# A change to a kernel

A Trainium2 kernel in raw Bass. Each change is traced through the code before it is run; then its result is given, and at the end why.

## The inputs

From the reference program:

~~~python
kernel_name = 'mk_gnn_ffn_d1_gnn_r8_68f33d'
~~~

The reference program's inputs, by name, type and shape:

~~~text
x: float32 [6250, 256]
src: int32 [106250]
dst: int32 [106250]
edge_weight: float32 [106250]
L0_gnn_W: float32 [256, 256]
L0_gnn_a1: float32 [256, 1]
L0_gnn_a2: float32 [256, 1]
L0_ffn_W_fx: float32 [256, 512]
L0_ffn_b_fx: float32 [512]
L0_ffn_W_x: float32 [256, 512]
L0_ffn_b_x: float32 [512]
L0_ffn_W_slice: float32 [64, 64]
L0_ffn_b_slice: float32 [64]
L0_ffn_W_q: float32 [64, 64]
L0_ffn_W_k: float32 [64, 64]
L0_ffn_W_v: float32 [64, 64]
L0_ffn_W_out: float32 [512, 256]
L0_ffn_b_out: float32 [256]
L0_ffn_temperature: float32 [1, 8, 1, 1]
~~~

## The kernel

This version passes the check below. Parts that the changes do not touch are left out, as marked.

~~~python
import numpy as np
from contextlib import ExitStack
import concourse.bass as bass
from concourse import mybir
F32 = mybir.dt.float32
BF16 = mybir.dt.bfloat16
I32 = mybir.dt.int32
U8 = mybir.dt.uint8
ALU = mybir.AluOpType
ACT = mybir.ActivationFunctionType
AX = mybir.AxisListType
P = 128
N = 6250
F = 256
E = 106250
NB = -(-N // P)
TAIL = N - (NB - 1) * P
ECOL = E // P
EREST = E - ECOL * P
EC = 832
TQ = 19
T = NB * TQ
OV = -(-(E // P + NB) // 2) * 2
PB = TQ * P + P
LL = NB * PB + OV * P + (EC - ECOL) * P
GC = 32
HC = GC // 2
NG = EC // GC
GS = GC + 1
VB = 2 * NB
G0 = 2
assert NG % 2 == 0 and (NG - G0) * 2 == NB - 1
UG = (5, 10, 15, TQ)
BF = 5
AH = 9
H = 8
G = 64
D = 64
HG = H * G
NP2 = H // 2
GW = F + 1
U = 8
Q = 7
assert NB % Q == 0
EPS = 1e-5
SCALE = float(D) ** -0.5
ds = bass.ds
class Chain:
    def __init__(self, eng, sem):
        self.eng, self.sem, self.n, self.loop, self.per = eng, sem, 0, 0, 0
    def __call__(self, ins):
        ins.then_inc(self.sem, 1)
        self.n += 1
        self.eng.wait_ge(self.sem, self.loop + self.n)
        return self
    def enter(self, i, first, per):
        self.loop = (i - first) * per
    def leave(self, count, per):
        self.loop = 0
        self.n += (count - 1) * per
def build(nc, x, src, dst, ew, W, a1, a2, W_fx, b_fx, W_x, b_x, W_slice, b_slice, W_q, W_k, W_v,
          W_out, b_out, temp, out, gtab, srt, ovs):
    with ExitStack() as ctx:
        def sb(name, shape, dt=F32):
            return ctx.enter_context(nc.sbuf_tensor(name, shape, dt))
        def sem(name):
            return ctx.enter_context(nc.semaphore(name))
        bank = [ctx.enter_context(nc.psum_tensor(f"bank{i}", [P, 512], F32)) for i in range(8)]
        res = sb("res", [P, NB, F])
        big = sb("big", [P, 4 * NB * P])
        swt = big[:, :].rearrange("p (c n) -> p c n", c=4)
        accf = big[:, 0:NB * GW]
        srec = sb("srec", [P, 2, T])
        rows_t = sb("rows", [P, TQ * GW])
        rows = rows_t[:, :].rearrange("p (u w) -> p u w", w=GW)
        S_t = sb("S", [P, TQ * P])
        S = S_t[:, :].rearrange("p (u r) -> p u r", r=P)
        class Carve:
            def __init__(self, t, at, end):
                self.t, self.at, self.end = t, at, end
            def __call__(self, n, dt=F32):
                v = self.t[:, self.at:self.at + n]
                self.at += n
                assert self.at <= self.end
                return v if dt == F32 else v.bitcast(dt)
        carve = Carve(big, NB * GW, 4 * NB * P)
        rowi = carve(EC, I32)
        coli = carve(EC, I32)
        ewf = carve(EC)
        packf = carve(EC)
        hif = carve(EC)
        hib = carve(EC // 2, BF16)
        rankf = carve(EC)
        slotf = carve(EC)
        scan = carve(EC)
        sloti = carve(EC, I32)
        tmpi = carve(EC, I32)
        zeros = carve(LL // P)
        cnt, ntf, ctf, base = carve(NB), carve(NB), carve(NB), carve(NB)
        nti = carve(NB, I32)
        first = carve(NB)
        limit = carve(NB)
        jump = carve(NB)
        st6 = carve(6 * NB).rearrange("p (b s) -> p b s", s=6)
        mean = carve(NB)
        var, lnv, rstd, nmr, nwt = carve(NB), carve(NB), carve(NB), carve(NB), carve(NB)
        carve = Carve(rows_t, 0, TQ * GW)
        mask = carve(EC // 4, U8)
        onesb = carve(EC // 2, BF16)
        lower = carve(P)
        lowerb = carve(P // 2, BF16)
        iotab = carve(P // 2, BF16)
        iota1 = carve(P)
        carve = Carve(big, 0, NB * GW)
        hot_s = [carve(HC * P).rearrange("p (j s) -> p j s", s=P) for k in range(2)]
        hot_v = [carve(HC * VB).rearrange("p (j v b) -> p j v b", v=2, b=NB) for k in range(2)]
        GSB = -(-NB * GS // 2)
        flags = [carve(GSB, BF16)[:, 0:NB * GS] for k in range(2)]
        flags3 = [t.rearrange("p (b j) -> p b j", j=GS) for t in flags]
        reset = carve(GSB, BF16)[:, 0:NB * GS]
        run = carve(GSB, BF16)[:, 0:NB * GS]
        run3 = run.rearrange("p (b j) -> p b j", j=GS)
        prod = carve(NB * GC // 2, BF16).rearrange("p (b j) -> p b j", j=GC)
        cntp = [carve(NB, BF16) for k in range(2)]
        runs = [carve(P)[0:VB, :] for k in range(2)]
        firstc = carve(1)
        over = carve(1)
        oneb = carve(1, BF16)[:, 0:1]
        carve = Carve(rows_t, 0, TQ * GW)
        offi = carve(OV, I32)
        iota_t = carve(OV)
        ge = carve(OV)
        orec = carve(2)
        oreci = carve(1, I32)
        oidx = carve(1, I32)
        olo = carve(2, I32)
        olof = carve(1)
        orow = carve(GW)
        oS = carve(P)
        carve = Carve(S_t, 0, TQ * P)
        Wg = carve(2 * GW).rearrange("p (k w) -> p k w", k=2)
        Gt = carve(2 * GW).rearrange("p (k w) -> p k w", k=2)
        a2b = carve(F)
        xn1 = carve(2 * F).rearrange("p (k f) -> p k f", k=2)
        xT1 = carve(2 * F).rearrange("p (k f) -> p k f", k=2)
        carve = Carve(rows_t, 0, TQ * GW)
        Wfx = carve(2 * HG).rearrange("p (k n) -> p k n", k=2)
        Wo = carve(NP2 * F).rearrange("p (c f) -> p c f", f=F)
        Pm = carve(NP2 * F).rearrange("p (c f) -> p c f", f=F)
        bfx = carve(HG)[0:1, :]
        nbT = carve(HG)[0:1, :]
        bob = carve(F)[0:G, :]
        W3 = carve(3 * P).rearrange("p (i n) -> p i n", n=P)
        carve = Carve(S_t, 0, TQ * P)
        stg = carve(2 * HG).rearrange("p (k n) -> p k n", k=2)
        ot = carve(2 * F).rearrange("p (k f) -> p k f", k=2)
        iota = sb("iota", [P, P])
        iotap = sb("iotap", [P, 1])
        ident = sb("ident", [P, P])
        ones = sb("ones", [P, P])
        valid = sb("valid", [P, NB])
        padf = sb("padf", [P, 1])
        a1b = sb("a1b", [P, F])
        Wxs = sb("Wxs", [P, 2, HG])
        bxs = sb("bxs", [1, HG])
        zrow = sb("zrow", [1, P])
        Ws2 = sb("Ws2", [P, P])
        tb = sb("tb", [P, H])
        bsr = sb("bsr", [1, G])
        bxc = sb("bxc", [P, NP2])
        Wxr = srec[:, :, :].rearrange("p t k -> p (t k)")[:, 0:1024].rearrange("p (k m f) -> p k m f", k=2, m=2)
        WxT = rows_t[:, 2048:2048 + 1024].rearrange("p (c f) -> p c f", f=F)
        novi = sb("novi", [1, 1], I32)
        slowi = sb("slowi", [1, 1], I32)
        idx = sb("idx", [VB, 2], I32)
        ctcol = sb("ctcol", [NB, 1])
        part = sb("part", [P, Q])
        sm = sb("sm", [P, 2, 4])
        hm = sb("hm", [P, 3, H])
        RI, ZD, ZA, EX, LG, LD, VA, LV, RS, NW, NM = range(11)
        bc = sb("bc", [P, 11])
        bst = sb("bst", [P, 6])
        bmv = sb("bmv", [P, 2])
        def col(n):
            return bc[:, n:n + 1]
        ring_s = sb("ring_s", [P, 2, U], I32)
        ring_r = sb("ring_r", [P, 2, U])
        ring_i = sb("ring_i", [P, 2, TQ], I32)
        loi = sb("loi", [P, TQ], I32)
        pki = sb("pki", [P, TQ], I32)
        lof = sb("lof", [P, 2, TQ])
        ovr = sb("ovr", [P, 2, GW])
        ag = sb("ag", [P, GW])
        xn = sb("xn", [P, F])
        xT = sb("xT", [P, F])
        pos = sb("pos", [P, F])
        neg = sb("neg", [P, F])
        lg = sb("lg", [P, HG])
        sw = sb("sw", [P, HG])
        def pairs(t, n=P):
            return t.rearrange("p (c n) -> p c n", n=n)
        MnT = S_t[:, 0:2 * HG].rearrange("p (k n) -> p k n", k=2)
        Mn = S_t[:, 2 * HG:4 * HG].rearrange("p (c f) -> p c f", f=F)
        tokc = pairs(S_t[:, 4 * HG:4 * HG + F], G)
        srf = srec[:, :, :].rearrange("p k t -> p (k t)")
        tokd = pairs(srf[:, 0:HG])
        qd = pairs(srf[:, HG:2 * HG])
        vd = pairs(srf[:, 2 * HG:3 * HG])
        kc = pairs(pos[:, :], G)
        ad = pairs(Wxs[:, 0, :])
        aT = pairs(Wxs[:, 1, :])
        oT = pairs(lg[:, :])
        al = pairs(sw[:, 0:F], G)
        nrm = sb("nrm", [P, 3, NP2])
        s_const = sem("s_const")
        s_tick = sem("s_tick")
        s_clear = sem("s_clear")
        s_zero = sem("s_zero")
        s_edge = sem("s_edge")
        s_zdma = sem("s_zdma")
        s_x = sem("s_x")
        s_w = sem("s_w")
        s_dve = sem("s_dve")
        s_act = sem("s_act")
        s_cnt = sem("s_cnt")
        s_pre = sem("s_pre")
        s_ctc = sem("s_ctc")
        s_slot = sem("s_slot")
        s_stage = sem("s_stage")
        s_scat = [sem(f"s_scat{k}") for k in range(2)]
        s_pack = sem("s_pack")
        s_flag = sem("s_flag")
        s_base = sem("s_base")
        s_bs = sem("s_bs")
        s_cp = sem("s_cp")
        s_tot = sem("s_tot")
        s_idx0 = sem("s_idx0")
        s_hs = sem("s_hs")
        s_hv = sem("s_hv")
        s_put = sem("s_put")
        s_out = sem("s_out")
        s_run = sem("s_run")
        s_long = sem("s_long")
        s_longt = sem("s_longt")
        s_slow = sem("s_slow")
        s_gen = sem("s_gen")
        s_srec0 = sem("s_srec0")
        s_srec1 = sem("s_srec1")
        s_free = sem("s_free")
        s_ti = sem("s_ti")
        s_ge = sem("s_ge")
        s_gs = sem("s_gs")
        s_nov = sem("s_nov")
        s_off = sem("s_off")
        s_orec = sem("s_orec")
        s_oidx = sem("s_oidx")
        s_orow = sem("s_orow")
        s_oS = sem("s_oS")
        s_oseg = sem("s_oseg")
        s_oadd = sem("s_oadd")
        s_ovd = sem("s_ovd")
        s_ovs = sem("s_ovs")
        s_ov = [sem(f"s_ov{k}") for k in range(2)]
        s_ev = sem("s_ev")
        s_wxt = sem("s_wxt")
        s_wxc = sem("s_wxc")
        s_wxs = sem("s_wxs")
        s_wxd = sem("s_wxd")
        s_var = sem("s_var")
        s_rs0 = sem("s_rs0")
        s_rs = sem("s_rs")
        s_xn = sem("s_xn")
        s_xt = sem("s_xt")
        s_xc = sem("s_xc")
        s_gm = sem("s_gm")
        s_gx = sem("s_gx")
        s_gt = sem("s_gt")
        s_gd = [sem(f"s_gd{k}") for k in range(2)]
        s_idx = sem("s_idx")
        s_row = [sem(f"s_row{u}") for u in range(TQ)]
        s_S = sem("s_S")
        s_seg = sem("s_seg")
        s_rel = sem("s_rel")
        s_ex = sem("s_ex")
        s_x1 = sem("s_x1")
        s_w3z = sem("s_w3z")
        s_w3 = sem("s_w3")
        s_z1 = sem("s_z1")
        s_l1 = sem("s_l1")
        s_l2 = sem("s_l2")
        s_zs = sem("s_zs")
        s_mz = sem("s_mz")
        s_lm = sem("s_lm")
        s_ls = sem("s_ls")
        s_le = sem("s_le")
        s_sw = sem("s_sw")
        s_wt = sem("s_wt")
        s_wc = sem("s_wc")
        s_M = sem("s_M")
        s_mid = sem("s_mid")
        s_mic = sem("s_mic")
        s_mia = sem("s_mia")
        s_wl = sem("s_wl")
        s_o = sem("s_o")
        s_os = sem("s_os")
        s_od = [sem(f"s_od{k}") for k in range(2)]
        wloads = []
        for k in range(2):
            wloads += [(Wg[:, k, 0:F], W[k * P:(k + 1) * P, :]),
                       (Wxr[:, k, :, :], W_x[k * P:(k + 1) * P, :].rearrange("p (m f) -> p m f", m=2)),
                       (Ws2[k * G:(k + 1) * G, k * G:(k + 1) * G], W_slice)]
        wloads += [(a1b[:, :], a1.rearrange("f o -> (f o)").partition_broadcast(P)),
                   (a2b, a2.rearrange("f o -> (f o)").partition_broadcast(P)),
                   (tb[:, :], temp.rearrange("a h b c -> (a h b c)").partition_broadcast(P)),
                   (bsr[:, :], b_slice.rearrange("(o n) -> o n", o=1))]
        wloads += [(bxc[:, c:c + 1], b_x[c * P:(c + 1) * P].rearrange("(p o) -> p o", o=1)) for c in range(NP2)]
        late = [(Wfx[:, k, :], W_fx[k * P:(k + 1) * P, :]) for k in range(2)]
        late += [(Wo[:, c, :], W_out[c * P:(c + 1) * P, :]) for c in range(NP2)]
        late += [(bfx, b_fx.rearrange("(o n) -> o n", o=1)), (bob, b_out.partition_broadcast(G))]
        for i, w in enumerate((W_q, W_k, W_v)):
            late += [(W3[k * G:(k + 1) * G, i, k * G:(k + 1) * G], w) for k in range(2)]
        LAST = NB - 1
        block = ctx.enter_context(nc.Block())
        @block.sync
        def _(sp):
            sp.wait_ge(s_clear, 1)
            for t, a in ((rowi, src), (coli, dst), (ewf, ew)):
                sp.dma_start(t[:, 0:ECOL], a[0:P * ECOL].rearrange("(p j) -> p j", p=P)).then_inc(s_edge, 16)
                sp.dma_start(t[0:EREST, ECOL:ECOL + 1],
                             a[P * ECOL:E].rearrange("(p j) -> p j", j=1)).then_inc(s_edge, 16)
            sp.wait_ge(s_clear, 3)
            sp.wait_ge(s_zero, 1)
# ... lines 333 to 339 left out
            def store_g(b, k):
                sp.wait_ge(s_gt, b + 1)
                sp.dma_start(gtab[ds(b * P, P), :], Gt[:, k, :]).then_inc(s_gd[k], 16)
# ... lines 343 to 354 left out
            def lists(lo, hi, sem):
                for k in range(2):
                    sp.dma_start(srec[:, k, lo * TQ:hi * TQ].rearrange("p (b t) -> p b t", t=TQ),
                                 srt[k * LL + lo * PB:k * LL + hi * PB, :].rearrange("(b q) o -> b (q o)", q=PB)[:, 0:TQ * P]
                                 .rearrange("b (p t) -> p b t", t=TQ)).then_inc(sem, 16)
# ... lines 360 to 372 left out
            def load_ov(b, k, start=False):
                if not start:
                    sp.wait_ge(s_ev, b - 1)
                sp.dma_start(ovr[:, k, :], ovs[:, ds(b, 1), :].rearrange("p o w -> p (o w)")).then_inc(s_ov[k], 16)
# ... lines 377 to 390 left out
            def store_o(b, k, n=P):
                sp.wait_ge(s_os, b + 1)
                sp.dma_start(out[ds(b * P, n), :], ot[0:n, k, :]).then_inc(s_od[k], 16)
# ... lines 394 to 400 left out
        def _(pool):
            pool.iota(iota[:, :], pattern=[[1, P]], base=0, channel_multiplier=0,
                      allow_small_or_imprecise_dtypes=True).then_inc(s_const, 1)
            pool.iota(iotap[:, :], pattern=[[1, 1]], base=0, channel_multiplier=1,
                      allow_small_or_imprecise_dtypes=True).then_inc(s_const, 1)
            pool.iota(slotf[:, ECOL:EC], pattern=[[P, EC - ECOL]], base=NB * PB + OV * P, channel_multiplier=1,
                      allow_small_or_imprecise_dtypes=True).then_inc(s_const, 1)
            pool.iota(firstc[0:VB, :], pattern=[[1, 1]], base=0, channel_multiplier=PB,
# ... lines 409 to 412 left out
            def values(g, k):
                pool.wait_ge(s_flag, g + 1)
                for h in range(2):
                    if not (isinstance(g, int) and g == 0):
                        pool.wait_ge(s_put, g * 2 + h - 1)
                    for i, t in enumerate((packf, ewf)):
                        m = pool.tensor_tensor(hot_v[h][:, :, i, :],
                                               flags3[k][:, :, 1 + h * HC:1 + (h + 1) * HC].rearrange("p b j -> p j b"),
                                               t[:, ds(g * GC + h * HC, HC)].unsqueeze(2).broadcast_to([P, HC, NB]), ALU.mult)
                    m.then_inc(s_hv, 1)
            def send(g, k):
                if isinstance(g, int) and g == 0:
                    pool.wait_ge(s_zdma, 32)
                else:
                    pool.wait_ge(s_run, g * 16)
                pool.wait_ge(s_idx0, g + 1)
                pool.wait_ge(s_out, g + 1)
                pool.sem_inc(s_tick, 1)
                pool.indirect_dma_start(
                    srt[:, :], bass.IndirectOffsetOnAxis(ap=idx[:, k:k + 1], axis=0), runs[k], None).then_inc(s_run, 16)
# ... lines 433 to 481 left out
            def gather(b, k, start=False):
                pool.wait_ge(s_idx, b + 1)
                for lo, hi in zip((0,) + UG, UG):
                    if not start:
                        pool.wait_ge(s_seg, b * TQ - TQ + hi)
                        pool.sem_inc(s_tick, 1)
                    for u in range(lo, hi):
                        pool.indirect_dma_start(
                            rows[:, u, :], None, gtab[:, :],
                            bass.IndirectOffsetOnAxis(ap=ring_i[:, k, u:u + 1], axis=0)).then_inc(s_row[u], 16)
            gather(0, 0, True)
            gather(1, 1)
            with pool.Fori(1, NB // 2) as i:
                for k in range(2):
                    gather(i * 2 + k, k)
            gather(LAST, 0)
        @block.vector
        def _(dve):
            step = Chain(dve, s_dve)
            v = nc.vector
            v.memset(rowi[:, ECOL:EC], NB * P)
            v.memset(coli[:, ECOL:EC], 0)
            v.memset(ewf[:, ECOL:EC], 0.0).then_inc(s_clear, 1)
            v.memset(zeros, 0.0).then_inc(s_clear, 1)
            v.memset(res[:, LAST, :], 0.0).then_inc(s_clear, 1)
            v.memset(Ws2[:, :], 0.0).then_inc(s_zero, 1)
            v.memset(zrow[:, :], 0.0).then_inc(s_zs, 1)
            v.memset(reset, 1.0)
            step(v.memset(oneb, 1.0))
            v.memset(reset.rearrange("p (b j) -> p b j", j=GS)[:, :, 0:1], 0.0)
            dve.wait_ge(s_const, 7)
            v.tensor_scalar(ident[:, :], iota[:, :], iotap[:, 0:1], None, ALU.is_equal)
            v.tensor_scalar(lower, iota[:, :], iotap[:, 0:1], None, ALU.is_gt)
            v.tensor_scalar(lowerb, iota[:, :], iotap[:, 0:1], None, ALU.is_gt)
            v.tensor_copy(iotab, iota[:, :])
            v.tensor_scalar(iota1, iota[:, :], 1.0, None, ALU.add)
            v.memset(valid[:, :], 1.0)
            step(v.tensor_scalar(over[0:VB, :], iotap[0:VB, :], float(NB), float(LL - NB * PB), ALU.is_ge, ALU.mult))
            step(v.tensor_tensor(firstc[0:VB, :], firstc[0:VB, :], over[0:VB, :], ALU.add))
            v.tensor_copy(idx[:, 0:1], firstc[0:VB, :]).then_inc(s_idx0, 1)
            step(v.tensor_scalar(padf[:, :], iotap[:, :], float(TAIL), None, ALU.is_ge))
            step(v.tensor_scalar(valid[:, LAST:NB], padf[:, :], -1.0, 1.0, ALU.mult, ALU.add))
            dve.wait_ge(s_edge, 96)
            step(v.tensor_scalar(sloti, rowi, 7, None, ALU.logical_shift_right))
            step(v.tensor_scalar(tmpi, rowi, P - 1, None, ALU.bitwise_and))
            step(v.tensor_copy(hif, sloti))
            step(v.tensor_copy(hib, sloti))
            step(v.scalar_tensor_tensor(tmpi, coli, 7, tmpi, ALU.logical_shift_left, ALU.bitwise_or))
            v.tensor_copy(packf, tmpi).then_inc(s_pack, 1)
            def flag(g, k):
                if not (isinstance(g, int) and g < 2):
                    dve.wait_ge(s_hv, g * 2 - 2)
                v.tensor_tensor(flags3[k][:, :, 1:GS],
                                hib[:, ds(g * GC, GC)].unsqueeze(1).broadcast_to([P, NB, GC]),
                                iotab[:, 0:NB].unsqueeze(2).broadcast_to([P, NB, GC]), ALU.is_equal).then_inc(s_flag, 1)
            def rank(g, k):
                start = isinstance(g, int) and g == 0
                dve.wait_ge(s_bs, g + 1)
                step(v.tensor_tensor_scan(run, reset, flags[k], 0.0, ALU.mult, ALU.add))
                if not (isinstance(g, int) and g < 2):
                    dve.wait_ge(s_tot, g - 1)
                v.tensor_tensor(cntp[k][:, :].rearrange("p (v b) -> p v b", v=2),
                                run3[:, :, GC:GS].rearrange("p b o -> p o b").broadcast_to([P, 2, NB]),
                                flags3[k][:, :, 0:1].rearrange("p b o -> p o b").broadcast_to([P, 2, NB]),
                                ALU.subtract).then_inc(s_cp, 1)
                step(v.tensor_tensor(prod, run3[:, :, 1:GS], flags3[k][:, :, 1:GS], ALU.mult))
                step(v.tensor_reduce(rankf[:, ds(g * GC, GC)], prod.rearrange("p b j -> p j b"), AX.X, ALU.add))
                for h in range(2):
                    if not start:
                        dve.wait_ge(s_put, g * 2 + h - 1)
                    v.tensor_tensor(hot_s[h],
                                    rankf[:, ds(g * GC + h * HC, HC)].unsqueeze(2).broadcast_to([P, HC, P]),
                                    iota1.unsqueeze(1).broadcast_to([P, HC, P]), ALU.is_equal).then_inc(s_hs, 1)
            def place(g, k, last=False):
                dve.wait_ge(s_tot, g + 1)
                if last:
                    return
                if not (isinstance(g, int) and g == 0):
                    dve.wait_ge(s_run, g * 16)
                v.tensor_scalar(idx[:, 1 - k:2 - k], bank[2][0:VB, 0:1], float(TQ * P), firstc[0:VB, :],
                                ALU.min, ALU.add).then_inc(s_idx0, 1)
            flag(0, 0)
            flag(1, 1)
            rank(0, 0)
            place(0, 0)
            flag(2, 0)
            rank(1, 1)
            place(1, 1)
            dve.wait_ge(s_w, 16 * len(wloads))
            for k in range(2):
                step(v.tensor_tensor_reduce(xn1[:, k, :], Wg[:, k, 0:F], a2b, 1.0, 0.0, ALU.mult, ALU.add,
                                            accum_out=Wg[:, k, F:GW]))
            step(v.tensor_scalar(tb[:, :], tb[:, :], 0.1, 5.0, ALU.max, ALU.min))
            step(v.reciprocal(tb[:, :], tb[:, :]))
            dve.wait_ge(s_wxs, 1)
            tbc = tb[:, :].unsqueeze(2)
            for k in range(2):
                v.tensor_tensor(Wxs[:, k, :].rearrange("p (h g) -> p h g", g=G),
                                bank[4 + k][:, :].rearrange("p (h g) -> p h g", g=G),
                                tbc.broadcast_to([P, H, G]), ALU.mult)
            step(v.tensor_tensor(bxs[:, :].rearrange("p (h g) -> p h g", g=G),
                                 bank[3][0:1, :].rearrange("p (h g) -> p h g", g=G),
                                 bsr[:, :].unsqueeze(1).broadcast_to([1, H, G]), ALU.add))
            v.tensor_tensor(bxs[:, :].rearrange("p (h g) -> p h g", g=G),
                            bxs[:, :].rearrange("p (h g) -> p h g", g=G),
                            tb[0:1, :].unsqueeze(2).broadcast_to([1, H, G]), ALU.mult).then_inc(s_wxd, 1)
            def stats(b, view):
                return v.bn_stats(st6[:, ds(b, 1), :].rearrange("p o s -> p (o s)"), view)
            def norm_stats():
                v.tensor_tensor(mean[:, :], st6[:, :, 1], st6[:, :, 4], ALU.add)
                step(v.tensor_tensor(var[:, :], st6[:, :, 1], st6[:, :, 4], ALU.subtract))
                step(v.scalar_tensor_tensor(var[:, :], var[:, :], 0.25, var[:, :], ALU.mult, ALU.mult))
                step(v.tensor_tensor(nwt[:, :], st6[:, :, 2], st6[:, :, 5], ALU.add))
                step(v.scalar_tensor_tensor(var[:, :], nwt[:, :], 1.0 / F, var[:, :], ALU.mult, ALU.add))
                step(v.tensor_scalar(var[:, :], var[:, :], EPS, None, ALU.add))
                v.tensor_scalar(nwt[:, :], var[:, :], 1.0, None, ALU.mult).then_inc(s_var, 1)
                dve.wait_ge(s_rs0, 1)
                step(v.tensor_tensor(nwt[:, :], var[:, :], rstd[:, :], ALU.mult))
                step(v.tensor_tensor(nwt[:, :], nwt[:, :], rstd[:, :], ALU.mult))
                step(v.tensor_scalar(nwt[:, :], nwt[:, :], -0.5, 1.5, ALU.mult, ALU.add))
                step(v.tensor_tensor(rstd[:, :], rstd[:, :], nwt[:, :], ALU.mult))
                v.scalar_tensor_tensor(nmr[:, :], mean[:, :], -0.5, rstd[:, :], ALU.mult, ALU.mult).then_inc(s_rs, 1)
            dve.wait_ge(s_x, 32)
            with dve.Fori(0, NB // Q) as i:
                for q in range(Q):
                    stats(i * Q + q, res[:, ds(i * Q + q, 1), :].rearrange("p o f -> p (o f)"))
            step(v.tensor_copy(part[:, 0:1], iota[:, 0:1]))
            norm_stats()
            def gate(b, k, first):
                dve.wait_ge(s_gx, b + 1)
                step(v.tensor_scalar(sm[:, k, 1:2], sm[:, k, 0:1], 1.0, None, ALU.add))
                if not first:
                    dve.wait_ge(s_gd[k], (b - k) * 8)
                step(v.reciprocal(Gt[:, k, F:GW], sm[:, k, 1:2]))
                v.tensor_scalar(Gt[:, k, 0:F], bank[3 + k][:, 0:F], Gt[:, k, F:GW], None,
                                ALU.mult).then_inc(s_gt, 1)
            def both(g, k, i, last=False):
                if not last:
                    flag(g + 1, 1 - k)
                if i is not None:
                    for j in range(2):
                        gate(i * 2 - 2 + j, j, isinstance(i, int) and i == 1)
                rank(g, k)
                place(g, k, last)
            both(G0, 0, None)
            both(G0 + 1, 1, 1)
            n0 = step.n
            with dve.Fori(1, (NG - G0) // 2 - 1) as i:
                step.enter(i, 1, 2 * (2 * 2 + 3))
                for k in range(2):
                    both(i * 2 + (G0 + k), k, i * 2 + k)
            assert step.n - n0 == 2 * (2 * 2 + 3)
            step.leave((NG - G0) // 2 - 2, 2 * (2 * 2 + 3))
            both(NG - 2, 0, NG - 2 - G0)
            both(NG - 1, 1, NG - 1 - G0, True)
            step(v.tensor_reduce(part[:, 0:1], rankf, AX.X, ALU.max))
            step(v.tensor_scalar(part[:, 1:2], part[:, 0:1], float(P), None, ALU.is_gt))
            step(v.tensor_scalar(part[0:VB, 2:3], bank[2][0:VB, 0:1], float(TQ * P), None, ALU.is_gt))
            v.tensor_tensor(part[0:VB, 1:2], part[0:VB, 1:2], part[0:VB, 2:3], ALU.max).then_inc(s_long, 1)
            dve.wait_ge(s_longt, 1)
            step(v.tensor_reduce(part[0:1, 3:4], bank[0][0:1, 0:P], AX.X, ALU.max))
            v.tensor_copy(slowi[:, :], part[0:1, 3:4]).then_inc(s_slow, 1)
            dve.wait_ge(s_slow, 1)
            slow = dve.to_reg(dve.value_load(slowi[0:1, 0:1], min_val=0, max_val=1))
            for j in range(2):
                gate(NB - 3 + j, j, False)
            gate(LAST, 0, False)
            with dve.If_ne(slow, 0):
                gstep = Chain(dve, s_gen)
                dve.wait_ge(s_run, 16 * NG)
                v.memset(accf, 0.0)
                with dve.Fori(0, NB // Q) as i:
                    gstep.enter(i, 0, Q + 1)
                    for q in range(Q):
                        gstep(v.tensor_scalar(scan, hif, iota[:, ds(i * Q + q, 1)], 0.0, ALU.is_equal, ALU.add,
                                              accum_out=part[:, q:q + 1]))
                    gstep(v.tensor_copy(cnt[:, ds(i * Q, Q)], part[:, :]))
                gstep.leave(NB // Q, Q + 1)
                dve.sem_inc(s_cnt, 1)
                gstep(v.tensor_scalar(first[:, :], iota[:, 0:NB], float(PB), None, ALU.mult))
                gstep(v.tensor_scalar(limit[:, :], first[:, :], float(TQ * P), None, ALU.add))
                dve.wait_ge(s_pre, 1)
                gstep(v.tensor_scalar(ntf[:, :], bank[0][:, 64:64 + NB], float(-TQ * P), 0.0, ALU.add, ALU.max))
                gstep(v.tensor_scalar(nti[:, :], ntf[:, :], float(P - 1), None, ALU.add))
                gstep(v.tensor_scalar(nti[:, :], nti[:, :], 7, None, ALU.logical_shift_right))
                gstep(v.tensor_copy(ntf[:, :], nti[:, :]))
                gstep(v.tensor_tensor_scan(ctf[:, :], ones[:, 0:NB], ntf[:, :], 0.0, ALU.mult, ALU.add))
                gstep(v.tensor_tensor(jump[:, :], ctf[:, :], ntf[:, :], ALU.subtract))
                gstep(v.tensor_scalar(jump[:, :], jump[:, :], float(P), float(NB * PB), ALU.mult, ALU.add))
                gstep(v.tensor_tensor(jump[:, :], jump[:, :], limit[:, :], ALU.subtract))
                gstep(v.tensor_tensor(base[:, :], first[:, :], bank[0][:, 0:NB], ALU.add))
                gstep(v.tensor_scalar(base[:, :], base[:, :], -1.0, None, ALU.add))
                v.tensor_scalar(novi[:, :], ctf[0:1, NB - 1:NB], 1.0, None, ALU.max).then_inc(s_nov, 1)
                dve.wait_ge(s_nov, 1)
                with dve.Fori(0, NB) as b:
                    gstep.enter(b, 0, 6)
                    gstep(v.tensor_scalar(mask[:, :], hif, iota[:, ds(b, 1)], None, ALU.is_equal))
                    gstep(v.tensor_tensor_scan(scan, onesb[:, :], mask[:, :], base[:, ds(b, 1)], ALU.mult, ALU.add))
                    dve.sem_inc(s_tick, 1)
                    gstep(v.copy_predicated(slotf, mask[:, :], scan))
                    gstep(v.tensor_scalar(scan, slotf, limit[:, ds(b, 1)], jump[:, ds(b, 1)], ALU.is_ge, ALU.mult))
                    gstep(v.scalar_tensor_tensor(scan, hif, iota[:, ds(b, 1)], scan, ALU.is_equal, ALU.mult))
                    gstep(v.tensor_tensor(slotf, slotf, scan, ALU.add))
                gstep.leave(NB, 6)
                v.tensor_copy(sloti, slotf).then_inc(s_slot, 1)
            with dve.If_ne(slow, 0):
                nov = dve.value_load(novi[0:1, 0:1], min_val=1, max_val=OV)
                dve.wait_ge(s_slot, 1)
                v.memset(ge, 0.0).then_inc(s_clear, 1)
                dve.wait_ge(s_ti, 1)
                dve.wait_ge(s_ctc, 1)
                v.tensor_copy(ctcol[:, :], bank[0][0:NB, 128:129]).then_inc(s_ge, 1)
                dve.wait_ge(s_ge, 1)
                v.tensor_scalar(ge[0:NB, :], iota_t[0:NB, :], ctcol[:, 0:1], None, ALU.is_ge).then_inc(s_ge, 1)
                dve.wait_ge(s_gs, 1)
                for c in range(2):
                    w = OV // 2
                    v.tensor_scalar(ge[0:1, c * w:(c + 1) * w], bank[1 + c][0:1, 0:w], float(LAST), float(GW),
                                    ALU.min, ALU.mult).then_inc(s_ge, 1)
                dve.wait_ge(s_ge, 4)
                v.tensor_copy(offi[0:1, :], ge[0:1, :]).then_inc(s_off, 1)
                dve.wait_ge(s_off, 1)
                v.memset(orow, 0.0).then_inc(s_oadd, 1)
                dve.wait_ge(s_oadd, 1)
                with dve.Fori(0, nov) as t:
                    dve.wait_ge(s_orec, t * 32 + 32)
                    v.tensor_copy(oreci, orec[:, 0:1]).then_inc(s_oS, 1)
                    dve.wait_ge(s_oS, t * 4 + 1)
                    v.tensor_scalar(oidx, oreci, 7, None, ALU.logical_shift_right).then_inc(s_oidx, 1)
                    v.tensor_scalar(olo[:, 0:1], oreci, P - 1, None, ALU.bitwise_and).then_inc(s_oS, 1)
                    dve.wait_ge(s_oS, t * 4 + 2)
                    v.tensor_copy(olof, olo[:, 0:1]).then_inc(s_oS, 1)
                    dve.wait_ge(s_oS, t * 4 + 3)
                    v.tensor_scalar(oS, iota[:, :], olof, orec[:, 1:2], ALU.is_equal, ALU.mult).then_inc(s_oS, 1)
                    off = dve.value_load(offi[0:1, ds(t, 1)], min_val=0, max_val=LAST * GW)
                    dve.wait_ge(s_oseg, t + 1)
                    v.tensor_tensor(accf[:, ds(off, GW)], accf[:, ds(off, GW)], bank[0][:, 0:GW], ALU.add).then_inc(s_oadd, 1)
                    dve.wait_ge(s_oadd, t + 2)
            step(v.tensor_copy(part[:, :], iota[:, 0:Q]))
            v.tensor_copy(var[:, 0:Q], part[:, :]).then_inc(s_ovd, 1)
            dve.wait_ge(s_srec0, 32)
            def decode(b, k):
                r = pki[:, :]
                step(v.tensor_copy(r, srec[:, 0, ds(b * TQ, TQ)]))
                step(v.tensor_scalar(loi[:, :], r, P - 1, None, ALU.bitwise_and))
                v.tensor_copy(lof[:, k, :], loi[:, :])
                v.tensor_scalar(ring_i[:, k, :], r, 7, None, ALU.logical_shift_right).then_inc(s_idx, 1)
                dve.wait_ge(s_idx, b + 1)
            def select(b, k, lo, hi, start=False):
                for u in range(lo, hi):
                    if not start:
                        dve.wait_ge(s_seg, b * TQ - TQ + u + 1)
                    v.tensor_scalar(S[:, u, :], iota[:, :], lof[:, k, u:u + 1], srec[:, 1, ds(b * TQ + u, 1)],
                                    ALU.is_equal, ALU.mult).then_inc(s_S, 1)
            def feat(b):
                return res[:, ds(b, 1), :].rearrange("p o f -> p (o f)")
            def take(b, k, last):
                dve.wait_ge(s_seg, b * TQ + TQ)
                dve.wait_ge(s_ov[k], (b - k) * 8 + 16)
                v.tensor_tensor(ag[:, :], bank[k][:, 0:GW], ovr[:, k, :], ALU.add).then_inc(s_ev, 1)
                dve.wait_ge(s_ev, b + 1)
                if last:
                    step(v.tensor_tensor(ag[:, F:GW], ag[:, F:GW], padf[:, :], ALU.add))
            def gnn(b):
                step(v.reciprocal(col(RI), ag[:, F:GW]))
                step(v.scalar_tensor_tensor(neg[:, :], ag[:, 0:F], col(RI), a1b[:, :], ALU.mult, ALU.mult,
                                            accum_out=col(ZD)))
                v.scalar_tensor_tensor(col(ZA), col(ZD), -1.0, col(ZD), ALU.mult, ALU.min).then_inc(s_z1, 1)
                step(v.tensor_scalar(neg[:, :], ag[:, 0:F], col(RI), 0.0, ALU.mult, ALU.min))
                dve.wait_ge(s_l1, b * 2 + 2)
                v.scalar_tensor_tensor(col(LD), col(ZD), 0.0, col(LG), ALU.max, ALU.add).then_inc(s_l2, 1)
                dve.wait_ge(s_rel, b + 1)
                step(v.tensor_tensor(pos[:, :], pos[:, :], feat(b), ALU.add))
                dve.wait_ge(s_ex, b + 1)
                v.scalar_tensor_tensor(feat(b), neg[:, :], -1.0, pos[:, :], ALU.add, ALU.add).then_inc(s_x1, 1)
                dve.wait_ge(s_x1, b + 1)
                dve.sem_inc(s_tick, 1)
                step(v.bn_stats(bst[:, :], feat(b)))
                dve.sem_inc(s_tick, 1)
                step(v.bn_aggr(bmv[:, :], bst[:, :]))
                v.tensor_scalar(col(VA), bmv[:, 1:2], EPS, None, ALU.add).then_inc(s_var, 1)
                dve.wait_ge(s_rs0, b + 2)
                step(v.scalar_tensor_tensor(col(NW), col(VA), col(RS), col(RS), ALU.mult, ALU.mult))
                step(v.tensor_scalar(col(NW), col(NW), -0.5, 1.5, ALU.mult, ALU.add))
                step(v.tensor_tensor(col(RS), col(RS), col(NW), ALU.mult))
                v.scalar_tensor_tensor(col(NM), bmv[:, 0:1], -1.0, col(RS), ALU.mult, ALU.mult).then_inc(s_rs, 1)
            def heads(t):
                return t.rearrange("p (h g) -> p h g", g=G)
            def softmax(b, start=False):
                dve.wait_ge(s_lm, b + 1)
                step(v.tensor_reduce(hm[:, 0, :], heads(bank[4][:, :]), AX.X, ALU.max))
                v.tensor_tensor(heads(lg[:, :]), heads(bank[4][:, :]),
                                hm[:, 0, :].unsqueeze(2).broadcast_to([P, H, G]), ALU.subtract).then_inc(s_ls, 1)
                dve.wait_ge(s_le, b + 1)
                step(v.tensor_reduce(hm[:, 1, :], heads(lg[:, :]), AX.X, ALU.add))
                step(v.reciprocal(hm[:, 2, :], hm[:, 1, :]))
                if not start:
                    dve.wait_ge(s_M, b)
                v.tensor_tensor(heads(sw[:, :]), heads(lg[:, :]),
                                hm[:, 2, :].unsqueeze(2).broadcast_to([P, H, G]), ALU.mult).then_inc(s_sw, 1)
            def main(b, k, left, start=False):
                if left >= 1:
                    select(b + 1, 1 - k, AH, TQ)
                take(b, k, left == 0)
                if left >= 2:
                    decode(b + 2, k)
                gnn(b)
                if left >= 2:
                    select(b + 2, k, 0, AH)
                if left == 0:
                    v.memset(W3[:, :, :], 0.0).then_inc(s_w3z, 1)
                softmax(b, start)
            decode(0, 0)
            decode(1, 1)
            select(0, 0, 0, TQ, True)
            select(1, 1, 0, AH)
            n0 = step.n
            main(0, 0, 2, True)
            main(1, 1, 2)
            per = step.n - n0
            dve.wait_ge(s_srec1, 32)
            with dve.Fori(1, NB // 2 - 1) as i:
                step.enter(i, 1, per)
                for k in range(2):
                    main(i * 2 + k, k, 2)
            step.leave(NB // 2 - 2, per)
            main(NB - 3, 0, 2)
            main(NB - 2, 1, 1)
            main(NB - 1, 0, 0)
            dve.wait_ge(s_M, NB)
            for t in (tokd, qd, vd, ad):
                v.memset(t[:, :, :], 0.0)
            step(v.tensor_scalar(nrm[:, 0, :], bank[5][:, 0:NP2], 1e-5, None, ALU.add))
            step(v.reciprocal(nrm[:, 1, :], nrm[:, 0, :]))
            step(v.tensor_tensor(nrm[:, 2, :], bank[5][:, 0:NP2], nrm[:, 1, :], ALU.mult))
            for c in range(NP2):
                m = v.tensor_scalar(Mn[:, c, :], bank[2 + c // 2][:, (c % 2) * F:(c % 2 + 1) * F], nrm[:, 1, c:c + 1], None,
                                    ALU.mult)
            m.then_inc(s_mic, 1)
            mid = [0]
            def waitmid():
                mid[0] += 1
                dve.wait_ge(s_mid, mid[0])
# ... lines 825 to 828 left out
            def halves(dst, psum, last=None):
                w = psum.rearrange("p (c n) -> p c n", n=P)
                v.tensor_copy(dst[0:G, :, 0:G], w[0:G, :, 0:G])
                return v.tensor_copy(dst[G:P, :, G:P], w[G:P, :, G:P])
# ... lines 833 to 862 left out
            def result(b, k, first):
                dve.wait_ge(s_o, b + 1)
                if not first:
                    dve.wait_ge(s_od[k], (b - k) * 8)
                v.tensor_tensor(ot[:, k, :], bank[4 + k][:, 0:F], feat(b), ALU.add).then_inc(s_os, 1)
# ... lines 868 to 874 left out
        def _(act):
# ... lines 876 to 881 left out
            def guess(n, d, t, v):
                act.wait_ge(s_var, n)
                step(a.activation(t, v, ACT.Ln))
                a.activation(d, t, ACT.Exp, scale=-0.5).then_inc(s_rs0, 1)
            def front(g, k):
                act.wait_ge(s_base, g + 1)
                if not (isinstance(g, int) and g < 2):
                    act.wait_ge(s_cp, g - 1)
                a.copy(flags3[k][:, :, 0:1].rearrange("p b o -> p (b o)"), bank[0][:, 0:NB]).then_inc(s_bs, 1)
            def runs_out(g, k):
                act.wait_ge(s_put, g * 2 + 2)
                if not (isinstance(g, int) and g < 2):
                    act.wait_ge(s_run, g * 16 - 16)
                a.copy(runs[k], bank[1 + 4 * k][0:VB, 0:P]).then_inc(s_out, 1)
            def xnorm(b, k, first):
                if not first:
                    act.wait_ge(s_xt, b - 1)
                a.activation(xn1[:, k, :], res[:, ds(b, 1), :].rearrange("p o f -> p (o f)"), ACT.Identity,
                             bias=nmr[:, ds(b, 1)], scale=rstd[:, ds(b, 1)]).then_inc(s_xn, 1)
            def xtrans(b, k, first):
                act.wait_ge(s_xt, b + 1)
                if not first:
                    act.wait_ge(s_gm, b - 1)
                a.copy(xT1[:, k, :], bank[6 + k][:, 0:F]).then_inc(s_xc, 1)
            def gate(b, k, first):
                act.wait_ge(s_gm, b + 1)
                if not first:
                    act.wait_ge(s_gt, b - 1)
                a.activation(sm[:, k, 0:1], bank[3 + k][:, F:GW], ACT.Exp, scale=-1.0).then_inc(s_gx, 1)
            def both(g, k, i, last=False):
                first = isinstance(i, int) and i == 0
                if not first:
                    for j in range(2):
                        gate(i * 2 - 2 + j, j, isinstance(i, int) and i == 1)
                for j in range(2):
                    xnorm(i * 2 + j, j, first)
                if not last:
                    front(g + 1, 1 - k)
                runs_out(g - 1, 1 - k)
                for j in range(2):
                    xtrans(i * 2 + j, j, first)
# ... lines 923 to 967 left out
            def keep(b):
                act.wait_ge(s_wt, b + 1)
                a.copy(swt[:, :, ds(b * P, P)], bank[7][:, :].rearrange("p (c n) -> p c n", n=P)).then_inc(s_wc, 1)
# ... lines 971 to 979 left out
            def load(b, k, first):
                if not first:
                    act.wait_ge(s_o, b - 1)
                a.copy(stg[:, k, :].rearrange("p (c n) -> p c n", n=P), swt[:, :, ds(b * P, P)]).then_inc(s_wl, 1)
# ... lines 984 to 990 left out
        def _(pe):
            def mm(o, l, r, start=True, stop=True):
                return nc.tensor.matmul(o, l, r, start=start, stop=stop, skip_group_check=True)
# ... lines 994 to 1005 left out
            def above(g, k):
                pe.wait_ge(s_flag, g + 1)
                if not (isinstance(g, int) and g == 0):
                    pe.wait_ge(s_bs, g)
                for j in range(GC):
                    m = mm(bank[0][:, 0:NB], lowerb, flags3[k][:, :, 1 + j], j == 0, j == GC - 1)
                m.then_inc(s_base, 1)
            def put(g, k, h):
                pe.wait_ge(s_hv, g * 2 + h + 1)
                pe.wait_ge(s_hs, g * 2 + h + 1)
                if h == 0 and not (isinstance(g, int) and g < 2):
                    pe.wait_ge(s_out, g - 1)
                for j in range(HC):
                    m = mm(bank[1 + 4 * k][0:VB, 0:P], hot_v[h][:, j, :, :].rearrange("p v b -> p (v b)"), hot_s[h][:, j, :],
                           h == 0 and j == 0, h == 1 and j == HC - 1)
                m.then_inc(s_put, 1)
            def total(g, k):
                pe.wait_ge(s_cp, g + 1)
                if not (isinstance(g, int) and g == 0):
                    pe.wait_ge(s_idx0, g + 1)
                mm(bank[2][0:VB, 0:1], cntp[k], oneb, isinstance(g, int) and g == 0, False).then_inc(s_tot, 1)
            def transposes(n, src, ps):
                pe.wait_ge(s_xn, n + 1)
                for c in range(2):
                    t = nc.tensor.transpose(ps[:, c * P:(c + 1) * P], src[:, c * P:(c + 1) * P], ident[:, :])
                t.then_inc(s_xt, 1)
            def xtrans(b, k, first):
                if not first:
                    pe.wait_ge(s_xc, b - 1)
                transposes(b, xn1[:, k, :], bank[6 + k])
            def support(b, k, first):
                pe.wait_ge(s_xc, b + 1)
                if not first:
                    pe.wait_ge(s_gt, b - 1)
                mm(bank[3 + k][:, 0:GW], xT1[:, k, 0:P], Wg[:, 0, :], True, False)
                mm(bank[3 + k][:, 0:GW], xT1[:, k, P:F], Wg[:, 1, :], False, True).then_inc(s_gm, 1)
            def both(g, k, i, last=False):
                first = isinstance(i, int) and i == 0
                if not last:
                    above(g + 1, 1 - k)
                for j in range(2):
                    xtrans(i * 2 + j, j, first)
                total(g, k)
                put(g, k, 0)
                for j in range(2):
                    support(i * 2 + j, j, first)
                put(g, k, 1)
# ... lines 1053 to 1075 left out
            with pe.If_ne(slow, 0):
# ... lines 1077 to 1088 left out
                with pe.Fori(0, nov) as t:
                    pe.wait_ge(s_orow, t * 16 + 16)
                    pe.wait_ge(s_oS, t * 4 + 4)
                    pe.wait_ge(s_oadd, t + 1)
                    mm(bank[0][:, 0:GW], oS, orow).then_inc(s_oseg, 1)
            pe.wait_ge(s_zs, 1)
            pe.wait_ge(s_wxd, 1)
# ... lines 1096 to 1099 left out
            def segment(b, k, lo, hi, start=False):
                for u in range(lo, hi):
                    pe.wait_ge(s_row[u], b * 16 + 16)
                    pe.wait_ge(s_S, b * TQ + u + 1)
                    if u == 0 and not start:
                        pe.wait_ge(s_ev, b - 1)
                    mm(bank[k][:, 0:GW], S[:, u, :], rows[:, u, :], u == 0, u == TQ - 1).then_inc(s_seg, 1)
            def logits(b, start=False):
                if not start:
                    pe.wait_ge(s_ls, b)
                pe.wait_ge(s_xc, b + NB + 1)
                mm(bank[4][:, :], ones[0:1, :], bxs[:, :], True, False)
                mm(bank[4][:, :], xT[:, 0:P], Wxs[:, 0, :], False, False)
                mm(bank[4][:, :], xT[:, P:F], Wxs[:, 1, :], False, True).then_inc(s_lm, 1)
            def sums(b, start=False):
                pe.wait_ge(s_sw, b + 1)
                if not start:
                    pe.wait_ge(s_wc, b)
                for c in range(NP2):
                    t = nc.tensor.transpose(bank[7][:, c * P:(c + 1) * P], sw[:, c * P:(c + 1) * P], ident[:, :])
                t.then_inc(s_wt, 1)
                for c in range(NP2):
                    w = sw[:, c * P:(c + 1) * P]
                    mm(bank[2 + c // 2][:, (c % 2) * F:(c % 2 + 1) * F], w, xn[:, :], False, False)
                    m = mm(bank[5][:, c:c + 1], w, valid[:, ds(b, 1)], False, False)
                m.then_inc(s_M, 1)
# ... lines 1126 to 1147 left out
            def waitmic(n=1):
                mic[0] += n
                pe.wait_ge(s_mic, mic[0])
# ... lines 1151 to 1189 left out
            def product(b, k, first):
                pe.wait_ge(s_wl, b + 1)
                if not first:
                    pe.wait_ge(s_os, b - 1)
                for c in range(NP2):
                    m = mm(bank[4 + k][:, 0:F], stg[:, k, c * P:(c + 1) * P], Pm[:, c, :], c == 0, c == NP2 - 1)
                m.then_inc(s_o, 1)
# ... lines 1197 to 1202 left out
_INS = ['x', 'src', 'dst', 'edge_weight', 'L0_gnn_W', 'L0_gnn_a1', 'L0_gnn_a2', 'L0_ffn_W_fx', 'L0_ffn_b_fx',
        'L0_ffn_W_x', 'L0_ffn_b_x', 'L0_ffn_W_slice', 'L0_ffn_b_slice', 'L0_ffn_W_q', 'L0_ffn_W_k', 'L0_ffn_W_v',
        'L0_ffn_W_out', 'L0_ffn_b_out', 'L0_ffn_temperature']
def kernel(**inputs):
# ... lines 1207 to 1212 left out
    for name in _INS:
        a = _np.ascontiguousarray(inputs[name])
        arrays[f"in_{name}_dram"] = a
        args.append(nc.dram_tensor(f"in_{name}_dram", a.shape, _mybir.dt.from_np(a.dtype), kind="ExternalInput").ap())
    out = nc.dram_tensor("out_0_dram", (N, F), F32, kind="ExternalOutput").ap()
    gtab = nc.dram_tensor("gated_rows_dram", (NB * P, GW), F32, kind="Internal").ap()
    srt = nc.dram_tensor("sorted_edges_dram", (2 * LL, 1), F32, kind="Internal").ap()
    ovs = nc.dram_tensor("overflow_sums_dram", (P, NB, GW), F32, kind="Internal").ap()
# ... lines 1221 to 1224 left out
~~~

## The check

Each version is built for the chip and then run in the instruction-level simulator with its race detector on. The run must end, and the outputs must be finite and agree with the reference within bounds. A version can fail by a data race, a semaphore race, a deadlock, NaN or inf, wrong values, a read of memory that it has not written, or a refusal by the build. The simulator fills memory that was never written with NaN and refuses most reads of bytes that still belong to an earlier tile.

## Change 1, to the kernel above

~~~diff
--- before.py
+++ after.py
@@ -18,7 +18,7 @@
 ECOL = E // P
 EREST = E - ECOL * P
 EC = 832
-TQ = 19
+TQ = 16
 T = NB * TQ
 OV = -(-(E // P + NB) // 2) * 2
 PB = TQ * P + P
@@ -30,9 +30,9 @@
 VB = 2 * NB
 G0 = 2
 assert NG % 2 == 0 and (NG - G0) * 2 == NB - 1
-UG = (5, 10, 15, TQ)
+UG = (5, 10, TQ)
 BF = 5
-AH = 9
+AH = 8
 H = 8
 G = 64
 D = 64
@@ -71,10 +71,10 @@
         swt = big[:, :].rearrange("p (c n) -> p c n", c=4)
         accf = big[:, 0:NB * GW]
         srec = sb("srec", [P, 2, T])
-        rows_t = sb("rows", [P, TQ * GW])
-        rows = rows_t[:, :].rearrange("p (u w) -> p u w", w=GW)
-        S_t = sb("S", [P, TQ * P])
-        S = S_t[:, :].rearrange("p (u r) -> p u r", r=P)
+        rows_t = sb("rows", [P, 19 * GW])
+        rows = rows_t[:, 0:TQ * GW].rearrange("p (u w) -> p u w", w=GW)
+        S_t = sb("S", [P, 19 * P])
+        S = S_t[:, 0:TQ * P].rearrange("p (u r) -> p u r", r=P)
         class Carve:
             def __init__(self, t, at, end):
                 self.t, self.at, self.end = t, at, end
@@ -104,7 +104,7 @@
         st6 = carve(6 * NB).rearrange("p (b s) -> p b s", s=6)
         mean = carve(NB)
         var, lnv, rstd, nmr, nwt = carve(NB), carve(NB), carve(NB), carve(NB), carve(NB)
-        carve = Carve(rows_t, 0, TQ * GW)
+        carve = Carve(rows_t, 0, 19 * GW)
         mask = carve(EC // 4, U8)
         onesb = carve(EC // 2, BF16)
         lower = carve(P)
@@ -126,7 +126,7 @@
         firstc = carve(1)
         over = carve(1)
         oneb = carve(1, BF16)[:, 0:1]
-        carve = Carve(rows_t, 0, TQ * GW)
+        carve = Carve(rows_t, 0, 19 * GW)
         offi = carve(OV, I32)
         iota_t = carve(OV)
         ge = carve(OV)
@@ -137,13 +137,13 @@
         olof = carve(1)
         orow = carve(GW)
         oS = carve(P)
-        carve = Carve(S_t, 0, TQ * P)
+        carve = Carve(S_t, 0, 19 * P)
         Wg = carve(2 * GW).rearrange("p (k w) -> p k w", k=2)
         Gt = carve(2 * GW).rearrange("p (k w) -> p k w", k=2)
         a2b = carve(F)
         xn1 = carve(2 * F).rearrange("p (k f) -> p k f", k=2)
         xT1 = carve(2 * F).rearrange("p (k f) -> p k f", k=2)
-        carve = Carve(rows_t, 0, TQ * GW)
+        carve = Carve(rows_t, 0, 19 * GW)
         Wfx = carve(2 * HG).rearrange("p (k n) -> p k n", k=2)
         Wo = carve(NP2 * F).rearrange("p (c f) -> p c f", f=F)
         Pm = carve(NP2 * F).rearrange("p (c f) -> p c f", f=F)
@@ -151,7 +151,7 @@
         nbT = carve(HG)[0:1, :]
         bob = carve(F)[0:G, :]
         W3 = carve(3 * P).rearrange("p (i n) -> p i n", n=P)
-        carve = Carve(S_t, 0, TQ * P)
+        carve = Carve(S_t, 0, 19 * P)
         stg = carve(2 * HG).rearrange("p (k n) -> p k n", k=2)
         ot = carve(2 * F).rearrange("p (k f) -> p k f", k=2)
         iota = sb("iota", [P, P])
~~~

### Trace

1. The diff, hunk by hunk:
 - `TQ = 16`: changes `T`, `PB`, `LL`, the shapes of `srec`, `ring_i`, `loi`, `pki`, `lof`, the count of `s_row` semaphores, and the threshold `TQ * P`.
 - `UG = (5, 10, TQ)`, `AH = 8`: gather groups and the split of `select`.
 - `rows_t` and `S_t` keep 19 units; `rows` and `S` become views of the first 16.
 - Five `Carve` limits on `rows_t` and `S_t` are written as 19.

2. Constants. N = 6250, NB = 49, E = 106250, ECOL = 830, EREST = 10. TQ*P = 2048, PB = 2176, T = 784. OV = 880 (830 + 49 = 879, rounded up to even) does not depend on TQ. LL/P = 49*17 + 880 + 2 = 1715, formerly 1862, so `zeros` shrinks and the `big` carve ends earlier.

3. Does every list still fit? 49*2048 = 100352 is less than 106250, so by count alone at least one block holds more than 2048 edges, whatever the input. `part[0:VB, 2:3]` becomes 1 for it, `slowi` is 1, and the `If_ne(slow, 0)` bodies run. The average is 2168 per block, so overflow of one or two tiles on most blocks is likely. The verdict therefore depends on the overflow path as well.

4. The fast sort with overflow. `place` writes `min(total, TQ * P) + firstc`. Take block 0 with total 2030: the run goes to 2030..2157, inside PB = 2176. At the clamp it goes to 2048..2175, the last slot of the pad. Block 48 ends at 49*2176, where the overflow area begins. For the weights, partition 49 has `firstc` = 49*PB + (LL - NB*PB) = LL. No run leaves its pad, and `send` waits `s_run` g*16 before the next run, so overlapping runs are ordered.

5. What do the pads do to the result? `lists` takes `[:, 0:TQ * P]` of each PB, viewed as `(p t)` with t = 16, so pad contents are never selected. For a full block all 2048 slots are rewritten by the slow path; for a short one it rewrites slots 0..count-1, and the rest hold the zeros of the zero DMA. Stale fast-path data does not survive in a slot that is read.

6. Slow slot arithmetic. `base` = first + prefix - 1; the scan adds the mask, giving unique slots. `limit` = first + 2048. `ntf` = max(count - 2048, 0), rounded up by +127 and >> 7: a block with 2176 gives 1, one with 2180 gives 2. `jump` = (ctf - ntf)*128 + NB*PB - limit moves slot `limit` to the block's first overflow tile. The `is_ge` product is gated by `hif == b`, so other blocks stay unmoved. The padding edges have hif = 49 and keep the `slotf` iota base `NB*PB + OV*P`, past the overflow tiles. Each value is below 2^24 and exact in float32.

7. Is there capacity? The tile total is at most (sum of excess)/128 + 49, below OV = 880, the bound on `nov`. `OV // 2` = 440 columns fit one bank. `offi` is at most 48*257, the `value_load` bound.

8. Slow-path ordering on the vector queue. `v.memset(accf, 0.0)` overlays `hot_s`, `hot_v`, `flags`, `run`, `runs`, `cntp`. It follows `dve.wait_ge(s_run, 16 * NG)`, so every send has completed; each followed `s_out`, which followed `s_put`, which followed `s_hv` and `s_hs`. `cntp` and `oneb` were last read by `total`, and `place(..., True)` waited `s_tot`. Each dependent pair in the slot loop goes through `gstep`, with `gstep.enter(b, 0, 6)` matching six calls, and Q + 1 = 8 in the count loop. The Trainium skill warns that the drain does not make a same-engine read after write safe; these waits provide the order.

9. The overflow loop for t = 0, 1. `s_oS` receives four increments per trip, and the waits are t*4+1, +2, +3 on the vector engine and t*4+4 on the tensor engine. `s_oadd` is 1 after the `orow` memset; the tensor engine waits t + 1 and the vector engine ends the trip at t + 2. `oS` is rewritten only after the previous `s_oseg` and the add. The producers of `orec` and `orow`, the scatter and the store of `accf` into `ovs` are left out; nothing is concluded from them beyond the waits `s_orec` and `s_orow`.

10. Overlays in `rows_t` on this path. `offi` 0..880, `iota_t` 880..1760, `ge` 1760..2640, then small items and `orow`, `oS` up to about 3032, inside both 4112 and 4883. These offsets depend on OV only, so they did not move. `mask` and `onesb` lie under `offi`, written after the `s_slot` wait; `WxT` 2048..3072 lies under part of `ge`, the small items, `orow` and `oS`, with its use finished before `s_wxd`.

11. Overlays that need the 19. `S_t`: 514 + 514 + 256 + 512 + 512 = 2308, inside 2432. `tokc` ends at 4*512 + 256 = 2304, inside 2432. The late `rows_t` carve: 1024*3 + 512 + 512 + 256 + 384 = 4736, inside 4883. All would exceed 16 units, and all fit 19.

12. Views of `srec`, which did shrink: 2*784 = 1568 columns. `Wxr` needs 1024. `tokd`, `qd`, `vd` need 3*512 = 1536. Both fit; `vd` leaves 32 columns.

13. The pipeline with AH = 8. `main(0)`: `select(1, 1, 8, 16)` waits `s_seg` 9..16, segments of block 0, whose S tiles were all written by `select(0, 0, 0, 16, True)`. `take(0)` waits 16. `select(2, 0, 0, 8)` waits 17..24, segments of block 1, whose tiles 0..7 were issued before `main(0)`; `segment(1)` has no `s_ev` requirement above 0. A middle trip, b = 20: segments 21 need `s_ev` 20, met by `take(19)`. Last: `main(47)` selects 48 from 8 on, and tiles 0..7 came from `main(46)`. No cycle appears.

14. Gathers. Group 10..15 waits `s_seg` b*16 - 16 + 16 = b*16, all of the prior block; groups 5 and 10 wait b*16 - 11 and b*16 - 6. Each covers its own rows. `s_row[u]` still gains 16 per block, one DMA each, matching `b * 16 + 16`. `s_tick` is only incremented.

15. Does running the slow path disturb PSUM sums? `sums` accumulates with start False into banks 2, 3 and 5, while the slow path also puts results into banks 0, 1 and 2. The printed `pe.wait_ge(s_zs, 1)` comes after the slow body; the lines that follow it are left out. Tensor writes land in issue order, as the Trainium skill's PSUM page states. `segment(0)` uses bank 0 only after `s_S`, issued by the vector engine after its last bank-0 add.

16. Weighing. Slots, capacity, overlays and semaphore counts all close with 16 tiles per block. The riskiest new access is the overflow sum `accf[:, ds(off, GW)]`, now certain to run; `s_oseg` and `s_oadd` close it, and `take` adds it through `ovr`. The residual doubt is the left-out part of the overflow path and its longer run. The forecast is a pass.

Verdict before the run: it passes the check (chance of passing: 73 in 100).

### Result

The version read memory that it had not written, or went out of bounds.

~~~text
RuntimeError: Attempt to read data for sbuf tensor big (id: 7) accessed memory that's partially uninitialized
~~~

## Trying a fix

The message says an instruction read bytes of `big` that were only partly written; it gives no line or column, so the place is likely, not certain. `TQ = 16` lowers a block's direct room to 2048 edges. As step 3 counts, 49*2048 = 100352 is below 106250, so the `slow` bodies now always run. `slotf` lies in `big`, and its only printed early write is the iota of columns `ECOL:EC`, 2 of 832. At b = 0 `copy_predicated(slotf, mask, scan)` fills only edges of block 0. The next `tensor_scalar(scan, slotf, ...)` reads all 832 columns, with edges of blocks 1 to 48 still unwritten. A left-out seed would disprove this. The repair must give columns `0:ECOL` a finite value before the loop; after the `s_const` wait it also follows the pool's writes and leaves the iota columns alone.

~~~diff
--- before.py
+++ after.py
@@ -517,4 +517,5 @@
             v.tensor_scalar(iota1, iota[:, :], 1.0, None, ALU.add)
             v.memset(valid[:, :], 1.0)
+            v.memset(slotf[:, 0:ECOL], 0.0)
             step(v.tensor_scalar(over[0:VB, :], iotap[0:VB, :], float(NB), float(LL - NB * PB), ALU.is_ge, ALU.mult))
             step(v.tensor_tensor(firstc[0:VB, :], firstc[0:VB, :], over[0:VB, :], ALU.add))
~~~

Every column of `slotf` is then written before the slot loop. The seed changes no slot: each real edge is overwritten in its own block, and `hif` equal to b gates the jump. The memset adds no semaphore count, and the following `step` waits behind it. The doubt is whether a left-out line already seeds `slotf`, or reads another part of `big`, such as the shrunken `zeros`; a second fault in the newly exercised overflow path is also possible. Chance of passing: 42 in 100.

The patched version passed the check.

The run confirms that seeding `slotf` ends the reported read and that the slow path then passes; the patched version was not run on a chip. It does not show which instruction the message stopped. By the code the patch only quiets the check: the unwritten values reached no final slot, so the outputs are the same. It keeps 16 tiles.

## Why change 1 failed

The rule that decides the case is the checker's: every element that a vector instruction such as this `tensor_scalar` reads must have been written, even if the value is discarded later. Before the change the branch likely protected these lines, since `slow` stays 0 if no block or rank exceeds its limit.

By the code, the stale values do not reach the result. The `is_ge` result times `jump` is multiplied by `hif == b`, so other blocks gain zero, and each real edge is overwritten when its own block comes. The code suggests that a chip would not be harmed (not run).

The trace in hindsight. Step 3 correctly found that the slow path must run, but steps 6 and 8 then checked its arithmetic and waits without asking who first wrote `slotf`. Step 6 says "other blocks stay unmoved" and assumes that those entries already hold something. Step 8 goes through the slot loop's ordering and stops at `gstep`.

The printed code showed the gap: `slotf = carve(EC)` is bare space, and no printed line fills the rest before the loop.

Step 16 named the `accf` addition as the riskiest access, though `accf` has its `v.memset(accf, 0.0)`, and its forecast of a pass was wrong. The slot loop's lines also stand in the passing kernel, where the threshold was 19 * 128 = 2432. No printed run shows the counts.

To carry over. When a change of a capacity constant forces a branch that was likely idle, trace the first write of every buffer that the branch reads, and treat a predicated copy as filling only its masked elements.
